# A change to a kernel

A Trainium2 kernel in Tile for eight cores. Each change is traced through the code before it is run; then its result is given, and at the end why.

## The inputs

From the reference program:

~~~python
kernel_name = 'mk_flamingo_gated_d1_seqx_r4_2bcc33'
~~~

The reference program's inputs, by name, type and shape, before any split over the cores:

~~~text
x: bfloat16 [8, 256, 512]
ctx_2048: bfloat16 [8, 256, 512]
mask_Bx1x2048_fk1: bfloat16 [8, 1, 512]
g_xattn: bfloat16 [1]
g_ffn: bfloat16 [1]
L0_xattn_Wq: bfloat16 [256, 256]
L0_xattn_bq: bfloat16 [256]
L0_xattn_Wk: bfloat16 [256, 256]
L0_xattn_bk: bfloat16 [256]
L0_xattn_Wv: bfloat16 [256, 256]
L0_xattn_bv: bfloat16 [256]
L0_ffn_Wr: bfloat16 [32, 512]
L0_ffn_U: bfloat16 [32, 512, 16]
L0_ffn_V: bfloat16 [32, 16, 512]
L0_ffn_attr: bfloat16 [32, 32]
L0_ffn_Wa: bfloat16 [1, 32]
~~~

## The kernel

This version passes the check below.

~~~python
from concourse import bass, mybir
from concourse.libnrt import PhysicalAddress
from concourse.masks import make_identity
from concourse.replica_groups import get_dma_mask_from_physical
import concourse.tile as tile
F32 = mybir.dt.float32
BF16 = mybir.dt.bfloat16
ALU = mybir.AluOpType
ACTF = mybir.ActivationFunctionType
ET = mybir.EngineType
AX = mybir.AxisListType
R8 = ("core_a", "core_b", "hbm")
T = 512
EPS = 1e-5
LIM_K, LIM_Q = 450.0, 200.0
def input_shard_spec():
    return {
        "x": (R8, None, None),
        "ctx_2048": (R8, None, None),
        "mask_Bx1x2048_fk1": (R8, None, None),
    }
def logical_to_phys(logical, node):
    for k in range(128):
        pa = PhysicalAddress.from_phys(k, node_id=node)
        if pa.to_logical() == logical:
            return pa
    raise AssertionError(logical)
def kernel(tc: tile.TileContext, ins: dict, outs: list) -> None:
    nc = tc.nc
    x_d, c_d, m_d = ins["x"], ins["ctx_2048"], ins["mask_Bx1x2048_fk1"]
    out = outs[0]
    V, G, S, P = nc.vector, nc.gpsimd, nc.scalar, nc.tensor
    FG = [(0, 128), (128, 64), (192, 64)]
    with (
        tc.sbuf_pool(name="const", bufs=1) as cp,
        tc.sbuf_pool(name="work", bufs=2) as wp,
        tc.sbuf_pool(name="epool", bufs=16) as ep,
        tc.psum_pool(name="ps_s", bufs=3) as ps_s,
        tc.psum_pool(name="ps_acc", bufs=1) as ps_acc,
        tc.psum_pool(name="ps_w", bufs=1) as ps_w,
    ):
        x_sb = cp.tile([128, 2, T], BF16, name="x_sb")
        ctx_sb = cp.tile([128, 2, T], BF16, name="ctx_sb")
        w_sb = cp.tile([128, 3, 2, 256], BF16, name="w_sb")
        nc.sync.dma_start(out=x_sb[:, 0], in_=x_d[0, 0:128, :])
        S.dma_start(out=x_sb[:, 1], in_=x_d[0, 128:256, :])
        nc.sync.dma_start(out=w_sb[:, 0], in_=ins["L0_xattn_Wk"].rearrange("(a p) c -> p a c", p=128))
        S.dma_start(out=w_sb[:, 1], in_=ins["L0_xattn_Wq"].rearrange("(a p) c -> p a c", p=128))
        nc.sync.dma_start(out=ctx_sb[:], in_=c_d[0].rearrange("(a p) t -> p a t", p=128))
        nc.sync.dma_start(out=w_sb[:, 2], in_=ins["L0_xattn_Wv"].rearrange("(a p) c -> p a c", p=128))
        ident = cp.tile([128, 128], BF16, name="ident")
        ones = cp.tile([128, 128], BF16, name="ones")
        bpad = cp.tile([1, 2, 16, 32], BF16, name="bpad")
        wT = cp.tile([128, 2, 2, 16, 32], BF16, name="wT")
        V.memset(ones[:], 1.0)
        G.affine_select(ident[:], ones[:], [[-1, 128]], ALU.is_equal, 0.0, base=0, channel_multiplier=1)
        V.memset(bpad[:], 0.0)
        V.memset(bpad[:, 0, :, 16:17], 1.0)
        V.memset(bpad[:, 1, :, 17:18], 999424.0)
        V.memset(wT[:], 0.0)
        eps_t = cp.tile([128, 1], F32, name="eps_t")
        V.memset(eps_t[:], EPS)
        ones_t = cp.tile([128, 128], BF16, name="ones_t")
        V.memset(ones_t[:], 1.0 / T)
        bones = cp.tile([128, 4], BF16, name="bones")
        lim = cp.tile([128, 2], F32, name="lim")
        V.memset(lim[:, 0:1], LIM_K)
        V.memset(lim[:, 1:2], LIM_Q)
        mhalf = cp.tile([128, 1], F32, name="mhalf")
        V.memset(mhalf[:], -0.5)
        mone = cp.tile([128, 4], F32, name="mone")
        G.memset(mone[:], -1.0)
        bvb = cp.tile([128, 256], BF16, name="bvb")
        msk = cp.tile([128, 4], BF16, name="msk")
        gg = cp.tile([128, 2], BF16, name="gg")
        for bi, nm in enumerate(("L0_xattn_bk", "L0_xattn_bq")):
            S.dma_start(out=bpad[:, bi, :, 0:16], in_=ins[nm].rearrange("(o h d) -> o h d", o=1, d=16))
        G.dma_start(out=msk[:], in_=m_d[0, 0].rearrange("(p c) -> p c", c=4))
        G.dma_start(out=bvb[:], in_=ins["L0_xattn_bv"].rearrange("(o c) -> o c", o=1).broadcast_to([128, 256]))
        G.dma_start(out=gg[:, 0:1], in_=ins["g_xattn"].rearrange("(o c) -> o c", o=1).broadcast_to([128, 1]))
        G.dma_start(out=gg[:, 1:2], in_=ins["g_ffn"].rearrange("(o c) -> o c", o=1).broadcast_to([128, 1]))
        S.preload_act_table_set("natural_log_exp_and_others")
        wr_sb = cp.tile([32, T], BF16, name="wr_sb")
        nc.sync.dma_start(out=wr_sb[:], in_=ins["L0_ffn_Wr"][:, :])
        attr_sb = cp.tile([32, 32], BF16, name="attr_sb")
        nc.sync.dma_start(out=attr_sb[:], in_=ins["L0_ffn_attr"][:, :])
        wa_sb = cp.tile([32, 1], BF16, name="wa_sb")
        nc.sync.dma_start(out=wa_sb[:], in_=ins["L0_ffn_Wa"].rearrange("o a -> a o"))
        u_sb = cp.tile([128, 32, 64], BF16, name="u_sb")
        v_sb = cp.tile([128, 4, T], BF16, name="v_sb")
        st = cp.tile([128, 2, V.BN_STATS_DIM], F32, name="st")
        mv = cp.tile([128, 2, 2], F32, name="mv")
        rstd = cp.tile([128, 2], F32, name="rstd")
        wvT = cp.tile([128, 2, 256], BF16, name="wvT")
        bias = cp.tile([128, 8], F32, name="bias")
        kT = cp.tile([128, 4, T], BF16, name="kT")
        qT = cp.tile([128, 4, T], BF16, name="qT")
        vaug = cp.tile([128, 4, 16, 17], BF16, name="vaug")
        def w_half(wi, o, pool, tag, act=False):
            pt = pool.tile([128, 2, 128], BF16, name="pt", tag=tag)
            for a in range(2):
                P.transpose(pt[:, a], w_sb[:, wi, o, a * 128 : (a + 1) * 128], ident[:])
            dst = wT[:, wi, :, 8 * o : 8 * o + 8, 0:16]
            src = pt[:].rearrange("p a (h d) -> p a h d", d=16)
            if wi == 0:
                V.tensor_copy(dst, src)
                return
            for a in range(2):
                if act:
                    S.activation(dst[:, a], src[:, a], ACTF.Copy, scale=rstd[:, a : a + 1])
                else:
                    V.tensor_scalar(dst[:, a], src[:, a], rstd[:, a : a + 1], None, ALU.mult)
        def project(i, which, pool, tag, act=False):
            src = ctx_sb if which == 0 else xc
            dst = kT if which == 0 else qT
            pp = pool.tile([128, T], F32, name="pp", tag=tag)
            for a in range(2):
                P.matmul(
                    pp[:],
                    wT[:, which, a].rearrange("p h d -> p (h d)")[:, i * 128 : (i + 1) * 128],
                    src[:, a],
                    start=a == 0,
                    stop=a == 1,
                )
            kq[i, which] = pp
            if act is not None:
                evac_kq(i, which, act)
        kq = {}
        sqk = {}
        okc, okn = {}, {}
        accs = {}
        unopened = set()
        def acc_of(i):
            if i not in accs:
                accs[i] = ps_acc.tile([128, T], F32, name="acc", tag="acc")
                unopened.add(i)
            return accs[i]
        def opens(i):
            if i in unopened:
                unopened.remove(i)
                return True
            return False
        def square(i, which, eng):
            t = cp.tile([128, T], BF16, name=f"sqk{which}{i}")
            src = (kT if which == 0 else qT)[:, i]
            eng.tensor_tensor(t[:], src, src, ALU.mult)
            sqk[i, which] = t
        def check_norms(i0):
            k = i0 // 2
            ch = acc_of(k)[:, 272:336].rearrange("p (w i c j) -> p w i c j", w=2, i=2, c=4)
            for w in range(2):
                for i in range(2):
                    for c in range(4):
                        P.matmul(
                            ch[:, w, i, c],
                            sqk[i0 + i, w][:, c * 128 : (c + 1) * 128],
                            bones[:],
                            start=opens(k),
                            stop=True,
                            skip_group_check=True,
                        )
            mx = cp.tile([128, 2], F32, name=f"mx{i0}")
            V.tensor_reduce(mx[:], ch.rearrange("p w i c j -> p w (i c j)"), AX.X, ALU.max)
            okc[i0] = cp.tile([128, 2], BF16, name=f"okc{i0}")
            V.tensor_tensor(okc[i0][:], mx[:], lim[:], ALU.is_le)
        def count_ok(i0):
            cn = accs[i0 // 2][0:1, 336:337]
            for w in range(2):
                P.matmul(
                    cn, okc[i0][:, w : w + 1], ones[:, 0:1], start=False, stop=w == 1, skip_group_check=True
                )
            okn[i0] = cp.tile([1, 1], mybir.dt.int32, name=f"okn{i0}")
            V.tensor_copy(okn[i0][:], cn)
        def evac_kq(i, which, act):
            pp = kq.pop((i, which))
            dst = kT if which == 0 else qT
            o = dst[:, i].rearrange("k (c p) -> k c p", c=4)
            r = pp[:].rearrange("k (p c) -> k c p", c=4)
            b = bias[:, 4 * which + i : 4 * which + i + 1]
            if act == "split":
                S.activation(o[:, 0:2], r[:, 0:2], ACTF.Identity, bias=b)
                V.tensor_scalar(o[:, 2:4], r[:, 2:4], b, None, ALU.add)
            elif act:
                S.activation(o, r, ACTF.Identity, bias=b)
            else:
                V.tensor_scalar(o, r, b, None, ALU.add)
        def v_weights(pool, tag):
            pt = pool.tile([128, 2, 256], BF16, name="ptv", tag=tag)
            for a in range(2):
                for o in range(2):
                    P.transpose(pt[:, a, o * 128 : (o + 1) * 128], w_sb[:, 2, o, a * 128 : (a + 1) * 128], ident[:])
            V.tensor_copy(wvT[:], pt[:])
        bvm = cp.tile([128, 4, 256], BF16, name="bvm")
        def project_v():
            pp = ps_s.tile([128, 4, 256], F32, name="ppv", tag="sp")
            for c in range(4):
                for a in range(2):
                    P.matmul(
                        pp[:, c],
                        ctx_sb[:, a].rearrange("k (p c) -> k c p", c=4)[:, c],
                        wvT[:, a],
                        start=a == 0,
                        stop=a == 1,
                    )
            return pp
        def evac_v(pp):
            for c in range(4):
                V.scalar_tensor_tensor(
                    vaug[:, c, :, 0:16],
                    pp[:, c].rearrange("p (h d) -> p h d", d=16),
                    msk[:, c : c + 1],
                    bvm[:, c].rearrange("p (h d) -> p h d", d=16),
                    ALU.mult,
                    ALU.add,
                )
        tg = cp.tile([128, 2], F32, name="tg")
        itmg = cp.tile([128, 4], F32, name="itmg")
        tmz = cp.tile([128, 4], F32, name="tmz")
        def gates():
            S.activation(tg[:], gg[:], ACTF.Exp, scale=2.0)
            G.tensor_scalar(tg[:], tg[:], 1.0, None, ALU.add)
            G.tensor_tensor(tg[:], tg[:], mone[:, 0:2], ALU.pow)
            G.tensor_scalar(tg[:], tg[:], -2.0, 1.0, ALU.mult, ALU.add)
            G.tensor_scalar(itmg[:], msk[:], tg[:, 0:1], None, ALU.mult)
            G.tensor_scalar(tmz[:], itmg[:], 0.0, 1e-30, ALU.is_equal, ALU.mult)
            G.tensor_tensor(itmg[:], itmg[:], tmz[:], ALU.add)
            G.tensor_tensor(itmg[:], itmg[:], mone[:], ALU.pow)
        xc = cp.tile([128, 2, T], BF16, name="xc")
        xcT = cp.tile([128, 4, 256], BF16, name="xcT")
        wrr = cp.tile([128, 4, 32], BF16, name="wrr")
        wrT = cp.tile([128, 4, 34], BF16, name="wrT")
        G.memset(wrT[:, :, 32], 1.0 / T)
        G.memset(wrT[:, :, 33], -1.0 / T)
        aw = cp.tile([128, 32], F32, name="aw")
        def prep_x():
            pt = ps_w.tile([128, 2, 4, 128], BF16, name="ptx", tag="w")
            for a in range(2):
                for c in range(4):
                    P.transpose(pt[:, a, c], xc[:, a].rearrange("k (p c) -> k c p", c=4)[:, c], ident[:])
            for a in range(2):
                V.tensor_copy(xcT[:, :, a * 128 : (a + 1) * 128], pt[:, a])
        def prep_router():
            pt = acc_of(0)[:, 340:500].rearrange("p (c s) -> p c s", c=5)
            for c in range(4):
                P.matmul(
                    pt[:, c],
                    wr_sb[:].rearrange("k (p c) -> k c p", c=4)[:, c],
                    ident[0:32, 0:32],
                    start=opens(0),
                    stop=True,
                    skip_group_check=True,
                )
            P.matmul(pt[0:32, 4], attr_sb[:], ident[0:32, 0:32], start=False, stop=True, skip_group_check=True)
            V.tensor_copy(wrr[:], pt[:, 0:4])
            atT = cp.tile([32, 32], BF16, name="atT")
            V.tensor_copy(atT[:], pt[0:32, 4])
            war = cp.tile([32, 128], BF16, name="war")
            V.tensor_copy(war[:], wa_sb[:].broadcast_to([32, 128]))
            router_in.extend([war, atT])
        router_in = []
        def prep_attr():
            war, atT = router_in
            pz = accs[1][:, 340:404].rearrange("p (w s) -> p w s", w=2)
            P.matmul(pz[:, 0], war[:], atT[:], start=False, stop=True, skip_group_check=True)
            for c in range(4):
                P.matmul(pz[:, 1], ones_t[:], wrr[:, c], start=False, stop=c == 3, skip_group_check=True)
            awl = cp.tile([128, 32], F32, name="awl")
            V.tensor_copy(awl[:], pz[:, 0])
            V.tensor_tensor(
                wrT[:, :, 0:32], wrr[:], pz[:, 1].unsqueeze(1).broadcast_to([128, 4, 32]), ALU.subtract
            )
            S.activation(aw[:], awl[:], ACTF.Exp, scale=-1.0)
        def router_gate():
            V.tensor_scalar(aw[:], aw[:], 1.0, None, ALU.add)
            V.reciprocal(aw[:], aw[:])
        uc = cp.tile([128, 4, T], BF16, name="uc")
        um = cp.tile([128, T], BF16, name="um")
        def u_view(c):
            return u_sb[:, :, c * 16 : (c + 1) * 16].rearrange("p s r -> p r s")
        um_ps = []
        def prep_um(half):
            if half == 0:
                um_ps.append(ps_w.tile([128, T], F32, name="pm", tag="w"))
            pm = um_ps[0]
            for c in (2 * half, 2 * half + 1):
                P.matmul(pm[:].rearrange("p (r s) -> p r s", r=16), ones_t[:], u_view(c), start=c == 0, stop=c == 3)
            if half == 1:
                V.tensor_copy(um[:], pm[:])
        def prep_u(c):
            G.tensor_tensor(
                uc[:, c].rearrange("p (r s) -> p r s", r=16),
                u_view(c),
                um[:].rearrange("p (r s) -> p r s", r=16),
                ALU.subtract,
            )
        at_t = [cp.tile([128, 4, n], BF16, name=f"at{g}") for g, (lo, n) in enumerate(FG)]
        x2_t = [cp.tile([128, 4, n], BF16, name=f"x2_{g}") for g, (lo, n) in enumerate(FG)]
        sq_t = [cp.tile([128, 4, n], BF16, name=f"sq{g}") for g, (lo, n) in enumerate(FG)]
        GRP = [(0, 0), (0, 64), (1, 0), (2, 0)]
        lands = [cp.tile([128, 8, T * n // 128], BF16, name=f"land{g}") for g, (lo, n) in enumerate(FG)]
        with tc.collective(
            replica_groups=[list(range(8))], shared_outs=[l[:] for l in lands], sems=3
        ) as cc:
            es = {}
            tail = {}
            def burst(n, hold=False, pre=0, pairs=(0, 1)):
                i, c = divmod(n, 4)
                held = None
                for pair in pairs:
                    sp = ps_s.tile([128, 2, T], F32, name="sp", tag="sp")
                    if pair == pairs[0]:
                        for _ in range(pre):
                            P.matmul(sp[:, 0], ident[:], x_sb[:, 0], start=True, stop=True)
                    for jj in range(2):
                        j = pair * 2 + jj
                        P.matmul(
                            sp[:, jj],
                            kT[32 * j : 32 * j + 32, i, c * 128 : (c + 1) * 128],
                            qT[32 * j : 32 * j + 32, i, :],
                            start=True,
                            stop=True,
                        )
                    e = ep.tile([128, 2, T], BF16, name="e")
                    es[n, pair] = e
                    def act(e=e, sp=sp):
                        S.activation(e[:], sp[:], ACTF.Exp, scale=0.25)
                    if hold and pair == 1:
                        held = act
                    else:
                        act()
                return held
            def pv(n, pair):
                i, c = divmod(n, 4)
                e = es.pop((n, pair))
                av = acc_of(i)[:, 0:272].rearrange("p (c h e) -> p c h e", c=4, h=4)
                for jj in range(2):
                    j = pair * 2 + jj
                    for tcn in range(4):
                        P.matmul(
                            av[:, tcn, j],
                            e[:, jj, tcn * 128 : (tcn + 1) * 128],
                            vaug[:, c, 4 * i + j],
                            start=opens(i),
                            stop=pair == 1 and c == 3 and jj == 1 and tcn == 3,
                            skip_group_check=True,
                        )
            def normalise(i, last):
                g, off = GRP[i]
                av = accs[i][:, 0:272].rearrange("p (c h e) -> p c h e", c=4, h=4)
                at = at_t[g][:, :, off : off + 64]
                r = wp.tile([128, 4, 4], F32, name="r")
                V.scalar_tensor_tensor(
                    r[:], av[:, :, :, 16], 1e-36, itmg[:].unsqueeze(2).broadcast_to([128, 4, 4]), ALU.max, ALU.mult
                )
                V.reciprocal(r[:], r[:])
                V.tensor_tensor(
                    at.rearrange("p c (h d) -> p c h d", d=16),
                    av[:, :, :, 0:16],
                    r[:].unsqueeze(3).broadcast_to([128, 4, 4, 16]),
                    ALU.mult,
                )
                if i >= 2:
                    add_x(i)
            def add_x(i):
                g, off = GRP[i]
                at, x2, sq = (t[:, :, off : off + 64] for t in (at_t[g], x2_t[g], sq_t[g]))
                E = V if i >= 1 else G
                E.tensor_tensor(x2, at, xcT[:, :, 64 * i : 64 * i + 64], ALU.add)
                E = G if i == 0 else V
                E.tensor_tensor(sq, x2, x2, ALU.mult)
            def exact_max(i0):
                mrow = cp.tile([1, 2, T], BF16, name=f"mrow{i0}")
                for i in range(2):
                    nc.sync.dma_start(
                        out=mrow[:, i].rearrange("o (c p) -> o c p", c=4),
                        in_=m_d[0].rearrange("o (p c) -> o c p", c=4),
                    )
                V.tensor_scalar(mrow[:], mrow[:], 1.0, None, ALU.subtract)
                for j in range(4):
                    nc.sync.dma_start(out=kT[32 * j + 17 : 32 * j + 18, i0 : i0 + 2], in_=mrow[:])
                nm = cp.tile([128, 4, 8], BF16, name=f"nm{i0}")
                mxr = cp.tile([128, 1], F32, name=f"mxr{i0}")
                for h in range(8):
                    i, j = i0 + h // 4, h % 4
                    for c in range(4):
                        sp = ps_w.tile([128, T], F32, name="spm", tag="w")
                        P.matmul(
                            sp[:],
                            qT[32 * j : 32 * j + 32, i, c * 128 : (c + 1) * 128],
                            kT[32 * j : 32 * j + 32, i, :],
                            start=True,
                            stop=True,
                        )
                        V.tensor_reduce(mxr[:], sp[:], AX.X, ALU.max)
                        V.tensor_scalar(nm[:, c, h : h + 1], mxr[:], -1.0, None, ALU.mult)
                nt = ps_w.tile([8, 4, 128], BF16, name="nt", tag="w")
                for c in range(4):
                    P.transpose(nt[:, c], nm[:, c], ident[:])
                nms = cp.tile([8, T], BF16, name=f"nms{i0}")
                V.tensor_copy(nms[:], nt[:].rearrange("h c p -> h (c p)"))
                for h in range(8):
                    i, j = i0 + h // 4, h % 4
                    nc.sync.dma_start(out=qT[32 * j + 16 : 32 * j + 17, i], in_=nms[h : h + 1, :])
                for n in range(4 * i0, max(es)[0] + 1):
                    i, c = divmod(n, 4)
                    for pair in range(2):
                        if (n, pair) not in es:
                            continue
                        e = es[n, pair]
                        for jj in range(2):
                            j = pair * 2 + jj
                            sp = ps_w.tile([128, T], F32, name="spr", tag="w")
                            P.matmul(
                                sp[:],
                                kT[32 * j : 32 * j + 32, i, c * 128 : (c + 1) * 128],
                                qT[32 * j : 32 * j + 32, i, :],
                                start=True,
                                stop=True,
                            )
                            sps = wp.tile([128, T], F32, name="sps")
                            V.tensor_copy(sps[:], sp[:])
                            S.activation(e[:, jj], sps[:], ACTF.Exp, scale=0.25)
            def guard(i0):
                assert all((n, pair) in es for n in range(4 * i0, max(es)[0]) for pair in range(2))
                engines = [ET.PE, ET.DVE, ET.Activation, ET.SP]
                ok = nc.values_load(okn[i0][:], engines=engines, min_val=0, max_val=256)
                with tc.If(ok < 256, preferred_fallthrough_block=False):
                    exact_max(i0)
            def ffn(g):
                lo, n = FG[g]
                last = g == 2
                hv = 128 // n
                w = T // hv
                at, x2, sq = at_t[g], x2_t[g], sq_t[g]
                def bank(shape, nm):
                    if last:
                        return ps_s.tile(shape, F32, name=nm, tag="sp")
                    return ps_w.tile(shape, F32, name=nm, tag="w")
                def score(dst, t, rhs, fresh):
                    for c in range(4):
                        for a in range(hv):
                            P.matmul(
                                dst[a * n : a * n + n], t[:, c], rhs(c), start=c == 0 and not fresh, stop=c == 3,
                                skip_group_check=True,
                            )
                def attn_back(dst, start):
                    pw = 128 // hv
                    for a in range(hv):
                        for c in range(4):
                            P.matmul(
                                dst[a * n : a * n + n].rearrange("k (p c) -> k c p", c=4)[:, c],
                                at[:, c],
                                ident[:, a * pw : a * pw + pw],
                                start=start and c == 0,
                                stop=not start and c == 3,
                                skip_group_check=True,
                            )
                def x_back(dst):
                    for a in range(hv):
                        P.matmul(
                            dst[a * n : a * n + n],
                            ident[:, lo % 128 : lo % 128 + n],
                            x_sb[:, lo // 128, a * w : a * w + w],
                            start=True,
                            stop=False,
                            skip_group_check=True,
                        )
                if last:
                    st2 = tail["st2"]
                    stt, sst = st2[:, 0], st2[:, 1]
                    hub = bank([128, T], "hub")[:]
                else:
                    stt = sst = accs[1 + g][:, 408:443]
                sc, ss = stt[:, 0:34], sst[:, 34:35]
                if last:
                    hu = hub[:, 192:448].rearrange("k (m t) -> k m t", m=4)
                score(sc, x2, lambda c: wrT[:, c], not last)
                score(ss, sq, lambda c: ones_t[:, 0:1], not last)
                if not last:
                    scs = wp.tile([128, 35], F32, name=f"scs{g}")
                    V.tensor_copy(scs[:], stt[:, 0:35])
                    sc, ss = scs[:, 0:34], scs[:, 34:35]
                def hidden(hu, ms=range(4)):
                    for m in ms:
                        for c in range(4):
                            P.matmul(
                                hu[:, m],
                                uc[:, c, m * 128 : (m + 1) * 128],
                                x2[:, c],
                                start=c == 0,
                                stop=c == 3,
                            )
                if last:
                    hidden(hu)
                rs = wp.tile([128, 1], F32, name=f"rs{g}")
                vb = wp.tile([128, 1], F32, name=f"vb{g}")
                m8 = wp.tile([128, 8], F32, name=f"m8{g}")
                if last:
                    mm = wp.tile([128, 2], F32, name=f"mm{g}")
                    V.tensor_copy(mm[:], sc[:, 32:34])
                    V.max(m8[:], sc[:, 0:32])
                    V.tensor_scalar(vb[:], mm[:, 0:1], mm[:, 1:2], EPS, ALU.mult, ALU.add)
                    S.activation(rs[:], ss, ACTF.Ln, bias=vb[:])
                    S.activation(rs[:], rs[:], ACTF.Exp, scale=-0.5)
                else:
                    V.tensor_scalar(vb[:], sc[:, 32:33], sc[:, 33:34], EPS, ALU.mult, ALU.add)
                    V.max(m8[:], sc[:, 0:32])
                    V.tensor_tensor(vb[:], vb[:], ss, ALU.add)
                    G.tensor_tensor(rs[:], vb[:], mhalf[:], ALU.pow)
                sc = sc[:, 0:32]
                d = wp.tile([128, 32], F32, name=f"d{g}")
                V.tensor_scalar(d[:], sc, m8[:, 0:1], None, ALU.subtract)
                if not last:
                    yield
                p = wp.tile([128, 32], F32, name=f"p{g}")
                z = wp.tile([128, 1], F32, name=f"z{g}")
                S.activation(p[:], d[:], ACTF.Exp, scale=rs[:], accum_out=z[:])
                yield
                hus = wp.tile([128, 4, n], BF16, name=f"hus{g}")
                if not last:
                    hu = bank([128, 4, n], "hu")[:]
                    hidden(hu)
                if last:
                    V.tensor_copy(hus[:], hu)
                    gx = hub[:, 448 : 448 + n]
                    xa = ps_acc.tile([128, w], F32, name="xa", tag="acc")[:]
                    x_back(xa)
                    attn_back(xa, False)
                    xs = wp.tile([128, w], F32, name=f"xs{g}")
                    S.copy(xs[:], xa)
                mp = wp.tile([128, 4, 32], BF16, name=f"mp{g}")
                s2 = wp.tile([128, 1], F32, name=f"s2{g}")
                ga = wp.tile([128, 1], F32, name=f"ga{g}")
                junk = wp.tile([128, 32], F32, name=f"junk{g}")
                hg = wp.tile([128, 4, n], BF16, name=f"hg{g}")
                V.scalar_tensor_tensor(
                    mp[:],
                    sc.unsqueeze(1).broadcast_to([128, 4, 32]),
                    m8[:, 1:2],
                    p[:].unsqueeze(1).broadcast_to([128, 4, 32]),
                    ALU.is_ge,
                    ALU.mult,
                    accum_out=s2[:],
                )
                def expand(src):
                    P.matmul(
                        gx,
                        src[0:n].rearrange("k q s -> k (q s)"),
                        ident[0:n, 0:n],
                        start=True,
                        stop=True,
                        skip_group_check=True,
                    )
                    V.tensor_tensor(hg[:], gx.unsqueeze(1).broadcast_to([128, 4, n]), hus[:], ALU.mult)
                if last:
                    expand(mp)
                V.scalar_tensor_tensor(junk[:], mp[:, 0], 4.0, aw[:], ALU.mult, ALU.mult, accum_out=ga[:])
                rr = wp.tile([128, 1], F32, name=f"rr{g}")
                co = wp.tile([128, 1], F32, name=f"co{g}")
                rt = wp.tile([128, 1], F32, name=f"rt{g}")
                V.scalar_tensor_tensor(rr[:], z[:], 4e-8, s2[:], ALU.mult, ALU.add)
                V.reciprocal(rr[:], rr[:])
                V.scalar_tensor_tensor(rt[:], rs[:], tg[:, 1:2], rr[:], ALU.mult, ALU.mult)
                V.scalar_tensor_tensor(co[:], ga[:], 0.8, rr[:], ALU.mult, ALU.mult)
                V.scalar_tensor_tensor(co[:], co[:], 3.6, rt[:], ALU.add, ALU.mult)
                if not last:
                    mpc = wp.tile([128, 4, 32], BF16, name=f"mpc{g}")
                    V.tensor_scalar(mpc[:], mp[:], co[:], None, ALU.mult)
                    V.tensor_copy(hus[:], hu)
                    yield
                    gx = bank([128, n], "gx")[:] if g == 0 else tail["st2"][:, 1, 64:128]
                    expand(mpc)
                    yield
                y = bank([128, w], "y")[:]
                yo = wp.tile([128, w], BF16, name=f"yo{g}")
                if not last:
                    x_back(y)
                    attn_back(y, False)
                    yield
                for m in range(4):
                    for a in range(hv):
                        P.matmul(
                            y[a * n : a * n + n],
                            hg[:, m],
                            v_sb[:, m, a * w : a * w + w],
                            start=last and m == 0,
                            stop=m == 3,
                            skip_group_check=True,
                        )
                if last:
                    V.scalar_tensor_tensor(yo[:], y, co[:], xs[:], ALU.mult, ALU.add)
                else:
                    S.copy(yo[:], y)
                send(g, yo)
            def send(g, yo):
                lo, n = FG[g]
                hv = 128 // n
                sem = cc.sems[g]
                for arm in tc.SwitchCoreId([ET.Pool, ET.SP], n=128):
                    base = arm.logical - arm.logical % 8
                    rank = arm.logical % 8
                    pas = [logical_to_phys(base + r, arm.node_id_4) for r in range(8)]
                    masks = [get_dma_mask_from_physical(pa.phys, pas[0].phys) for pa in pas]
                    if rank:
                        cc.remote_dma(
                            lands[g][:, rank],
                            yo[:],
                            remote_sem=sem,
                            pid=pas[0].pnc,
                            routing_id=pas[0].rid,
                            dma_engine_mask=masks[rank],
                        )
                    else:
                        if g == 0:
                            cc.wait_entry_barrier(synchronizes=[l[:] for l in lands])
                        store(g, out[0:1, lo : lo + n, :], yo[:].unsqueeze(1))
                        cc.wait_inc(sem, sum(bin(m).count("1") for m in masks[1:]), acquire=[lands[g][:]])
                        store(g, out[1:8, lo : lo + n, :], lands[g][:, 1:8])
            def store(g, dst, src):
                n = FG[g][1]
                if n == 128:
                    nc.sync.dma_start(out=dst.rearrange("b t h -> t b h"), in_=src)
                    return
                for a in range(2):
                    nc.sync.dma_start(
                        out=dst[:, :, a * 256 : a * 256 + 256].rearrange("b t h -> t b h"),
                        in_=src[a * n : a * n + n],
                    )
            with tc.manual_schedule(engines={ET.PE, ET.DVE, ET.Activation, ET.Pool}):
                warm = ps_w.tile([128, T], F32, name="warm", tag="w")
                def warm_up(k):
                    for _ in range(k):
                        P.matmul(warm[:, 0:128], ones[:], ones[:], start=True, stop=True)
                warm_up(26)
                G.memset(u_sb[:, 0, 0:1], 0.0)
                nc.sync.dma_start(out=u_sb[:], in_=ins["L0_ffn_U"].rearrange("s (p c) r -> p s (c r)", c=4))
                for qq in range(4):
                    nc.sync.dma_start(
                        out=v_sb[32 * qq : 32 * qq + 32],
                        in_=ins["L0_ffn_V"].rearrange("s (m q) h -> q s m h", q=4)[qq],
                    )
                V.bn_stats(st[:, 0], x_sb[:, 0])
                V.bn_stats(st[:, 1], x_sb[:, 1])
                for a in range(2):
                    V.bn_aggr(mv[:, a], st[:, a : a + 1])
                S.activation(rstd[:], mv[:, :, 1], ACTF.Ln, bias=eps_t[:])
                S.activation(rstd[:], rstd[:], ACTF.Exp, scale=-0.5)
                w_half(0, 0, ps_s, "sp")
                for a in range(2):
                    V.tensor_scalar(xc[:, a], x_sb[:, a], mv[:, a, 0:1], None, ALU.subtract)
                w_half(1, 0, ps_s, "sp", act=True)
                warm_up(9)
                project(0, 0, ps_s, "sp", act=None)
                bps = ps_acc.tile([128, 8], F32, name="bps", tag="acc")
                for w in range(2):
                    for n in range(4):
                        P.matmul(
                            bps[:, 4 * w + n : 4 * w + n + 1],
                            bpad[:, w].rearrange("o h d -> o (h d)")[:, n * 128 : (n + 1) * 128],
                            ones[0:1, 0:1],
                            start=True,
                            stop=True,
                        )
                    if w == 0:
                        V.tensor_copy(bias[:, 0:4], bps[:, 0:4])
                        evac_kq(0, 0, False)
                        project(0, 1, ps_s, "sp", act=None)
                    else:
                        S.copy(bias[:, 4:8], bps[:, 4:8])
                        evac_kq(0, 1, True)
                gates()
                v_weights(ps_w, "w")
                for c in range(4):
                    G.tensor_copy(vaug[:, c, :, 16], msk[:, c : c + 1].broadcast_to([128, 16]))
                    V.tensor_scalar(bvm[:, c], bvb[:], msk[:, c : c + 1], None, ALU.mult)
                G.affine_select(bones[:], ones[:, 0:4], [[-32, 4]], ALU.is_ge, 0.0, base=0, channel_multiplier=1)
                G.affine_select(bones[:], bones[:], [[32, 4]], ALU.is_ge, 0.0, base=15, channel_multiplier=-1)
                burst(0)
                ppv = project_v()
                w_half(0, 1, ps_w, "w")
                w_half(1, 1, ps_acc, "acc")
                evac_v(ppv)
                def dummy(k):
                    wd = ps_w.tile([128, T], F32, name="wd", tag="w")
                    for _ in range(k):
                        P.matmul(wd[:], ident[:], x_sb[:, 0], start=True, stop=True)
                gens = {}
                def step(g):
                    def run():
                        if g not in gens:
                            gens[g] = ffn(g)
                        next(gens[g], None)
                    return run
                def proj(i, w):
                    return lambda: project(i, w, ps_w, "w")
                def u(c):
                    return lambda: prep_u(c)
                def sqr(i, w, eng):
                    return lambda: square(i, w, eng)
                def warm_acc(k):
                    def run():
                        for _ in range(k):
                            P.matmul(
                                accs[max(accs)][:, 408:512], ident[:], x_sb[:, 0, 0:104], start=False, stop=True,
                                skip_group_check=True,
                            )
                    return run
                def um_half(h):
                    return lambda: prep_um(h)
                def norm(i):
                    return lambda: normalise(i, i == 3)
                def ax(i):
                    return lambda: add_x(i)
                def count(i0):
                    return lambda: count_ok(i0)
                def fall(i0):
                    return lambda: guard(i0)
                def norms(i0):
                    return lambda: check_norms(i0)
                def b(n, *pairs):
                    return lambda: burst(n, pairs=pairs or (0, 1))
                def av(n, *pairs):
                    def run():
                        for pair in pairs or (0, 1):
                            pv(n, pair)
                    return run
                def held(n):
                    return lambda: tail.update(held=burst(n, hold=True))
                def release():
                    tail.pop("held")()
                def st2():
                    tail["st2"] = ps_s.tile([128, 2, T], F32, name="stt", tag="sp")
                program = [
                    [b(1), proj(1, 0), sqr(0, 0, G), sqr(0, 1, G), sqr(1, 0, G)],
                    [b(2), proj(1, 1), sqr(1, 1, V), prep_router],
                    [b(3), proj(2, 0), sqr(2, 0, G), norms(0)],
                    [b(4), count(0), proj(2, 1), sqr(2, 1, G), fall(0)],
                    [b(5), proj(3, 0), sqr(3, 0, G), av(0), av(1), av(2)],
                    [b(6), proj(3, 1), sqr(3, 1, V), av(3), norm(0)],
                    [b(7), um_half(0), norms(2), av(4), prep_attr, um_half(1), u(0), u(1), router_gate],
                    [b(8), count(2), av(5), prep_x, ax(0)],
                    [b(9), fall(2), av(6), u(2), u(3)],
                    [b(10), av(7), norm(1), ax(1)],
                    [b(11), step(0), av(8), step(0)],
                    [b(12), av(9), step(0), av(10)],
                    [b(13), av(11), norm(2), step(0)],
                    [b(14), step(1), step(0)],
                    [b(15), step(0), av(12), step(1), av(13), av(14), step(1), av(15), norm(3)],
                    [st2, step(1), step(1), step(2), step(1), step(2)],
                ]
                for slot in program:
                    for f in slot:
                        f()
~~~

## The check

Each version is built for the chip and then run in the instruction-level simulator with its race detector on. The run must end, and the outputs must be finite and agree with the reference within bounds. A version can fail by a data race, a semaphore race, a deadlock, NaN or inf, wrong values, a read of memory that it has not written, or a refusal by the build. The simulator fills memory that was never written with NaN and refuses most reads of bytes that still belong to an earlier tile. Tile gives a tile its slot at its first write; tiles of one tag take their slots in the order in which the code first writes them, while other ready work may be reordered; a deadlock over slots is found when the kernel is built. The race detector takes semaphore waits and drains, with what follows from them, as order. Queue order serves between TensorE's matmuls and transposes, except in the row-tile case below; on another engine it does not order a compute instruction's write after an earlier compute instruction's read, whatever the distance. It also counts as data races, when nothing orders them, two engines on one PSUM bank and 32-partition quadrant, reads included; two matmuls from different row tiles of one tiling mode into one bank and quadrant; and two Pool instructions in which different Q7 cores both read or both write the same 16 partitions, the cores being counted from each operand's start partition. A wait on an engine's compute instruction covers its earlier compute instructions. Most reads of SBUF or PSUM bytes last written under another tensor's name are refused, padding included.

## Change 1, to the kernel above

~~~diff
--- before.py
+++ after.py
@@ -733,16 +733,16 @@
                 program = [
                     [b(1), proj(1, 0), sqr(0, 0, G), sqr(0, 1, G), sqr(1, 0, G)],
                     [b(2), proj(1, 1), sqr(1, 1, V), prep_router],
-                    [b(3), proj(2, 0), sqr(2, 0, G), norms(0)],
-                    [b(4), count(0), proj(2, 1), sqr(2, 1, G), fall(0)],
-                    [b(5), proj(3, 0), sqr(3, 0, G), av(0), av(1), av(2)],
-                    [b(6), proj(3, 1), sqr(3, 1, V), av(3), norm(0)],
-                    [b(7), um_half(0), norms(2), av(4), prep_attr, um_half(1), u(0), u(1), router_gate],
-                    [b(8), count(2), av(5), prep_x, ax(0)],
-                    [b(9), fall(2), av(6), u(2), u(3)],
-                    [b(10), av(7), norm(1), ax(1)],
-                    [b(11), step(0), av(8), step(0)],
-                    [b(12), av(9), step(0), av(10)],
+                    [b(3), proj(2, 0), sqr(2, 0, V)],
+                    [b(4), norms(0), proj(2, 1), sqr(2, 1, G)],
+                    [b(5), count(0), um_half(0), um_half(1), fall(0), u(0)],
+                    [b(6), av(0), av(1), av(2), proj(3, 0), sqr(3, 0, G)],
+                    [b(7), av(3), norm(0), proj(3, 1), sqr(3, 1, V)],
+                    [b(8), av(4), prep_attr, av(5), router_gate, u(1)],
+                    [b(9), av(6), prep_x, ax(0), av(7), norm(1), ax(1)],
+                    [b(10), norms(2), step(0), count(2), step(0)],
+                    [fall(2), b(11), step(0), av(8), u(2), u(3)],
+                    [b(12), av(9), av(10)],
                     [b(13), av(11), norm(2), step(0)],
                     [b(14), step(1), step(0)],
                     [b(15), step(0), av(12), step(1), av(13), av(14), step(1), av(15), norm(3)],
~~~

### Trace

1. Diff, in order (one hunk, `program`).
 - Slot 3: `sqr(2, 0, G)` moves to V; `norms(0)` leaves for slot 4 (acc bank of `accs[0]`, columns 272:336).
 - Slot 4: `norms(0)` enters; `count(0)` and `fall(0)` leave.
 - Slot 5: `count(0)`, both `um_half` calls (tag "w" of `ps_w`, one slot), `fall(0)`, `u(0)`; the av calls and `proj(3,0)` leave.
 - Slots 6 and 7: av(0..3), `norm(0)`, `proj(3, *)`, `sqr(3, *)`.
 - Slot 8: av(4), `prep_attr`, av(5), `router_gate`, `u(1)`.
 - Slot 9: av(6), `prep_x`, `ax(0)`, av(7), `norm(1)`, `ax(1)`.
 - Slot 10: `norms(2)`, `step(0)`, `count(2)`, `step(0)`.
 - Slot 11: `fall(2)`, b(11), `step(0)`, av(8), `u(2)`, `u(3)`.
 - Slot 12: b(12), av(9), av(10), with no step.

2. `norms(0)` needs `sqk[0,0]`, `[0,1]`, `[1,0]`, `[1,1]`. Slots 1 and 2 make all four. `norms(2)` needs indices 2 and 3: (2,0) in slot 3, (2,1) in slot 4, (3,0) in slot 6, (3,1) in slot 7. All precede slot 10. The engine V is legal for `eng.tensor_tensor(t[:], src, src, ALU.mult)` on SBUF bf16.

3. Does the single "acc" slot survive the new order? `accs[0]` is opened by `prep_router` in slot 2, then used by norms(0), count(0), av(0..3) and norm(0) in slot 7. `accs[1]` is first written by av(4) in slot 8, after norm(0). `prep_attr` then finds `accs[1]` existing. In slot 10 `norms(2)` uses k = 1, and `opens(1)` is already false, so it writes columns 272:336 without `start`. The Trainium skill's PSUM page says the opening `first_mm` clears the bits of the whole 2 KiB bank, so those columns begin by overwriting. `count(2)` at column 336 and the scores at 408:443 are disjoint from them. `accs[2]` begins with av(8) in slot 11, after `V.tensor_copy(scs[:], stt[:, 0:35])` in slot 10. No slot cycle appears.

4. Do the `guard` assertions hold? At `fall(0)` `max(es)` has n = 5, so n = 0..4 must be present; av(0) comes one slot later. At `fall(2)` b(10) is the newest, so n = 8 and 9 are needed; av(8) is later in that slot. Both hold. Each count precedes its guard.

5. Slots of `ep` (16): live `e` tiles after b(5) are 12, and after b(6) 14, before av(0) pops any. After b(7) they are 6 + 4 = 10 (n = 3..7). Sixteen is never passed.

6. Tag "w": `pm` opens and closes within slot 5, `V.tensor_copy(um[:], pm[:])` being its last read. The next "w" user is `exact_max(0)` inside the If, or `proj(3, 0)` in slot 6. In slot 9 `prep_x` is copied out at once. The order is linear.

7. Queries and keys: b(8) reads index 2, whose `qT` comes from slot 4's `proj(2, 1)`; b(12) reads index 3, from slots 6 and 7. `ax(0)` follows `norm(0)` and `prep_x`; `ax(1)` follows `norm(1)`. The first `step(0)` in slot 10 therefore has `x2_t[0]` and `sq_t[0]` complete, and `wrT` comes from `prep_attr` in slot 8.

8. Now the trips of generator `ffn(0)`. First call: scores, `d`, then `if not last: yield`. Second call: `S.activation(p[:], d[:], ACTF.Exp, ...)`, then `yield`. Third call: `hu = bank([128, 4, n], "hu")[:]` followed by `hidden(hu)`. Hence the two calls of slot 10 stop just before `hidden`, and the one in slot 11 runs it.

9. `hidden` loops m = 0..3 and c = 0..3 over `uc[:, c, m * 128 : (m + 1) * 128]`. At m = 0 the operands are `uc[:, 0, 0:128]`, `uc[:, 1, 0:128]`, then `uc[:, 2, 0:128]` and `uc[:, 3, 0:128]`. Who wrote them? The only writer of `uc` is `prep_u(c)`. `u(0)` runs in slot 5 and `u(1)` in slot 8. `u(2)` and `u(3)` stand in slot 11 after `step(0)` and av(8).

10. Could the reads be put off until the writes? Dependencies follow trace order: when the matmul is traced, no write of `uc[:, 2]` exists, so it gets no read-after-write wait. The later Pool subtraction would wait on the read instead. The manual schedule names PE and Pool as well. Python calls the closures at once with `for f in slot: f()`, so nothing is lazy beyond the yields counted in step 8. Before the change, u(2) and u(3) ran in slot 9 and the third `step(0)` in slot 12, which was sound.

11. Could an earlier fill cover columns 2 and 3? `uc` is a "const" tile with no memset and no DMA among the printed lines. Its slot exists, since u(0) wrote part of it, but 2 × 512 bf16 elements per partition are unwritten when read. The simulator has NaN there, and the sums for c = 2 and 3 carry it into `hu`, `hus`, `hg` and `y` of group 0.

12. Remaining places: six calls of `step(0)` remain in total (two, one, one, one, one), so `send(0, yo)` is still reached. Only the order of u(2) and u(3) against the third call is broken.

13. Weighing: the PSUM, slot and guard orders close. The read of `uc[:, 2]` and `uc[:, 3]` before their only writer is certain on every schedule. The forecast is a failure at the `hidden` matmul of group 0, as a read of memory never written; NaN in the output is the same fault seen later.

Verdict before the run: it reads memory that it has not written, or goes out of bounds (chance of passing: 3 in 100).

### Result

The version read memory that it had not written, or went out of bounds.

~~~text
concourse.bass_interp.WorkerFailure: Worker process crashed during simulation: 1 (exit code 1), 2 (exit code 1), 3 (exit code 1), 4 (exit code 1), 5 (exit code 1), 6 (exit code 1), 7 (exit code 1), 8 (exit code 1)
Worker 1 raised RuntimeError: Attempt to read data for sbuf tensor uc_180 (id: 44) accessed memory that's uninitialized
(The other workers' errors are in this exception's `raised`, and on stderr.)
~~~

## Trying a fix

Steps 8 and 9 found this fault: the message's unwritten `uc_180` is the tile `uc`, whose parts `uc[:, 2]` and `uc[:, 3]` the third `step(0)` reads before `u(2)` and `u(3)`. Both calls have to precede that step; slot 11 itself has room for them.

~~~diff
--- before.py
+++ after.py
@@ -742,5 +742,5 @@
                     [b(9), av(6), prep_x, ax(0), av(7), norm(1), ax(1)],
                     [b(10), norms(2), step(0), count(2), step(0)],
-                    [fall(2), b(11), step(0), av(8), u(2), u(3)],
+                    [fall(2), b(11), u(2), u(3), step(0), av(8)],
                     [b(12), av(9), av(10)],
                     [b(13), av(11), norm(2), step(0)],
~~~

All four parts of `uc` are now traced before `hidden`, so the matmuls wait for the Pool writes. `um` and `u_sb` are ready since slot 5, and the subtractions wait for nothing from `step(0)`, so no cycle arises. The six calls of `step(0)`, the `ep` count and the order on tags "w" and "acc" stay as traced. What remains is a fault that the early read hid, in the moved `norms(2)` or `fall(2)`; none is visible. Chance of passing: 90 in 100.

The patched version passed the check.

The run confirms that with `u(2), u(3)` ahead of slot 11's `step(0)` the read is in order, and that no second fault shows in this check; the patched version was not run on a chip. The patch cures the fault. It gives up only the change's late place for the two Pool calls: `hidden`, and `av(8)` queued behind it on TensorE, now wait for them. No other place needs mending.

## Why change 1 failed

The deciding rule, that unwritten bytes may as a rule not be read, is the check's; the order comes from the code. In a kernel like this one, without a loop or a manual dependency, a dependency can only hold a read back for a write traced before it. Before the change `u(2), u(3)` ran in slot 9 and the third `step(0)` in slot 12, which protected the lines of `hidden`.

A chip would be harmed too (not run): the matmul would multiply leftover SBUF bytes into group 0's hidden values.

The trace in hindsight. The forecast was right. Steps 8 to 10 decided it. Recounted: after b(5) 12 `e` tiles live, after b(6) 14, after b(7) 10; six `step(0)` calls against five yields.

The result settles step 11's doubt: no unseen line fills `uc[:, 2]` and `uc[:, 3]` in time, as the read was refused. The NaN in the output that steps 11 and 13 describe was not shown, since the run stopped at the read. The patched version keeps the change's order of `um_half`, the av calls, `norms(2)`, `count(2)` and `fall(2)`, and it passed, so that order held in the simulator, as steps 3 to 6 expected.

To carry over. When calls that resume a generator, or calls that write what it reads, are moved in a hand-written program list, count its yields to find which call runs each read, and check that every slice it reads has been written by an earlier entry or earlier in the same call.
